# A change to a kernel

A Trainium2 kernel in Tile. Each change is traced through the code before it is run; then its result is given, and at the end why.

## The inputs

From the reference program:

~~~python
kernel_name = 'mk_cond_resid_d1_seqx_r2_324d77'
_drawn_inputs = setup_inputs
def setup_inputs(seed: int=0):
    np.random.seed(seed)
    _w = jnp.asarray
    def _rec_inputs():
        import jax
        import jax.numpy as jnp
        _rk = jax.random.key(seed)
        x = 7.22e-05 + 1 * jax.random.normal(jax.random.fold_in(_rk, 1), (16, 512, 1024), jnp.float32)
        _lenS = 512 - jax.random.randint(jax.random.fold_in(_rk, 7), (16,), 0, max(1, 512 // 4) + 1, jnp.int32)
        _lenS2 = 512 - jax.random.randint(jax.random.fold_in(_rk, 8), (16,), 0, max(1, 512 // 4) + 1, jnp.int32)
        cond_2048 = jax.random.bernoulli(jax.random.fold_in(_rk, 11), 0.5063, (16, 1024)).astype(jnp.float32)
        return (x, cond_2048)
    x, cond_2048 = _rec_inputs()
    def _L0_cond_setup():
        import jax, jax.numpy as jnp
        import numpy as np
        NH = 8
        NEG = -1e+30
        key = jax.random.key(seed)
        k1, k2, k3, k4 = jax.random.split(key, 4)
        B, D, T = (4, 512, 1024)
        x = jax.random.normal(k1, (B, D, T), dtype=jnp.float32)
        mask = jax.random.randint(k2, (B, T), 0, 2).astype(jnp.float32)
        lim = float(np.sqrt(6.0 / (D + D)))
        Wq = jax.random.uniform(k3, (D, D), dtype=jnp.float32, minval=-lim, maxval=lim)
        Wo = jax.random.uniform(k4, (D, D), dtype=jnp.float32, minval=-lim, maxval=lim)
        return {'x': x, 'mask': mask, 'Wq': Wq, 'Wo': Wo}
    _L0_cond_all = _L0_cond_setup()
    _L0_cond_in = {k: v for k, v in _L0_cond_all.items() if k in ('Wq', 'Wo')}
    del _L0_cond_all
    return {'x': x, 'cond_2048': cond_2048, 'L0_cond_Wq': _L0_cond_in['Wq'], 'L0_cond_Wo': _L0_cond_in['Wo']}
def setup_inputs(seed=0):
    import zlib
    import numpy as np
    out = dict(_drawn_inputs(seed))
    spreads = {}
    factors = {}
    for name, (base, spread) in spreads.items():
        noise = np.random.default_rng([zlib.crc32(name.encode()), seed]).standard_normal(out[name].shape)
        drawn = base * np.exp(spread * noise) if base else spread * noise
        out[name] = jnp.asarray(drawn.astype(out[name].dtype))
    for name, factor in factors.items():
        out[name] = (out[name] * factor).astype(out[name].dtype)
    return out
~~~

## The kernel

This version passes the check below. Parts that the changes do not touch are left out, as marked.

~~~python
from contextlib import ExitStack, contextmanager
import numpy as np
import concourse.bacc as bacc
import concourse.bass as bass
import concourse.tile as tile
from concourse import mybir
from concourse.bass_utils import run_bass_kernel_spmd
from concourse.masks import make_identity
F32 = mybir.dt.float32
F32R = mybir.dt.float32r
F16 = mybir.dt.float16
I32 = mybir.dt.int32
AF = mybir.ActivationFunctionType
ALU = mybir.AluOpType
AX = mybir.AxisListType
PS = bass.MemoryType.PSUM
P = 128
D = 512
T = 1024
H = 8
DK = 64
NP = H // 2
DC = D // P
TB = T // P
SCALE = 0.125
NEG = -1.0e30
C = 544
CT = C - 512
CQ = C + 2
# ... lines 30 to 34 left out
SX = 256.0
SW = 4096.0
XMAX = 32768.0
WMAX = 16384.0
HPO = 300
FIRST = {544: 40, 528: 54, 512: 0}
class Fast:
    def __init__(self, ctx, tc, x, x_nat, mask_t, wq_t, wo_t, out):
# ... lines 43 to 49 stand in the diff
        self.one = pool("one", 1)
        self.dram = pool("dram", 8, space=bass.MemoryType.DRAM)
        self.ps_m = pool("ps_m", 2, space=PS)
        self.begun = ExitStack()
        self.ps_0 = self.begun.enter_context(tc.tile_pool(name="ps_0", bufs=2, space=PS))
        self.ps_w = self.begun.enter_context(tc.tile_pool(name="ps_w", bufs=1, space=PS))
        self.context_out, self.left, self.read, self.spots, self.spot_reads = None, [], [], False, []
        self.main = lambda: pool("ps_s", 1, space=PS).tile([P, 6, 512], F32, tag="s", name="pss")
        self.st = {}
# ... lines 59 to 64 left out
        self.src = {"q": wq_t, "o": wo_t}
        self.setup(mask_t)
    def sb(self, shape, dt, tag, bufs=1):
        return self.one.tile(shape, dt, tag=tag, bufs=bufs, name=tag)
    def pm(self, shape):
        return self.ps_m.tile(shape, F32, tag="m", name="pm")
    def setup(self, mask_t):
        nc, const = self.nc, self.const
        B = self.B
        fixed = self.fixed = lambda name, shape, dt=F32: const.tile(shape, dt, name=name)
        self.mt = fixed("mt", [P, B, TB])
        nc.sync.dma_start(out=self.mt, in_=mask_t)
        self.tri = fixed("tri", [P, P], F16)
        nc.vector.memset(self.tri, 1.0)
        nc.gpsimd.affine_select(out=self.tri, in_=self.tri, pattern=[[1, P]], compare_op=ALU.is_gt, fill=0.0,
                                base=0, channel_multiplier=-1)
        self.on16 = fixed("on16", [P, P], F16)
        nc.vector.memset(self.on16, 1.0)
        def iota(name, shape, pattern, base=0, mult=0, dt=F32):
            t = fixed(name, shape, dt)
            nc.gpsimd.iota(t, pattern=pattern, base=base, channel_multiplier=mult,
                           allow_small_or_imprecise_dtypes=True)
            return t
        self.tok = iota("tok", [P, TB], [[P, TB]], 0, 1)
        self.kk = iota("kk", [P, NB - 1], [[P, NB - 1]], P, 0)
        self.ionb = iota("ionb", [P, NB], [[1, NB]], 0, 0)
        self.io128 = iota("io128", [P, P], [[1, P]], 0, 0, F16)
        self.ident = fixed("ident", [P, P])
        make_identity(nc, self.ident)
        self.slot5 = iota("slot5", [P, 5], [[P, 5]], 0, 1)
        self.row = iota("row", [P, C - NMIN], [[1, C - NMIN]], NMIN, 0)
        self.n = fixed("n", [P, B])
        self.lo = fixed("lo", [P, B, TB], F16)
        self.oht = fixed("oht", [P, B, TB, NB], F16)
        self.hit = fixed("hit", [P, B, 5])
# ... lines 100 to 114 stand in the diff
        nc.vector.tensor_reduce(self.quad, self.ident.rearrange("p (r t) -> p r t", r=HG), AX.X, ALU.add)
# ... lines 116 to 122 stand in the diff
            nc.gpsimd.memset(t, 0.0)
        self.two = fixed("two", [P, DK], F16)
        nc.vector.tensor_tensor(self.two, self.ident[:, :DK], self.ident[:, DK:], ALU.add)
        self.big = fixed("big", [P, self.B + 2 * DC])
        self.par = fixed("par", [P, 2])
        nc.vector.tensor_tensor(self.par, self.quad[:, 0:2], self.quad[:, 2:4], ALU.add)
        self.low = fixed("low", [P, 1])
        nc.vector.tensor_reduce(self.low, self.ident.rearrange("p (r k t) -> p k r t", r=HG, k=2)[:, 1], AX.XY, ALU.add)
        self.sign = fixed("sign", [P, 1])
        nc.vector.tensor_scalar(self.sign, self.low, -2.0, 1.0, ALU.mult, ALU.add)
    def load(self, name, c, half=None, after=None):
        if name not in self.w:
            self.w[name] = tuple(self.fixed("w" + name + k, [P, DC, D], F16) for k in "hl")
        cols = slice(0, D) if half is None else slice(half * D // 2, (half + 1) * D // 2)
        raw = self.sb([P, D], F32, "xa", 13)[:, cols]
        self.once(self.nc.sync.dma_start(out=raw, in_=self.src[name][c * P:(c + 1) * P, cols]), after)
        self.raw[name, c, half] = raw, cols
    def split(self, name, c, half=None):
        nc = self.nc
        raw, cols = self.raw[name, c, half]
        hi, lo = (w[:, c, cols] for w in self.w[name])
# ... lines 144 to 152 stand in the diff
        key = self.sb([P, B], F32, "sc", 3)
# ... lines 154 to 190 stand in the diff
        NC = B * TB
        bs = slice(b0, b1)
        n = self.n[:, bs]
        mb, mh = self.act
        pr = self.pm([P, B, TB])
        nc.tensor.matmul(pr, lhsT=self.tri, rhs=mh, start=True, stop=False)
        for s in range(1, TB):
            nc.tensor.matmul(pr[:, :, s:], lhsT=self.on16, rhs=mh[:, :, :TB - s], start=False, stop=(s == TB - 1))
        pn = self.pm([P, B])
        for j in range(TB):
            self.pe = nc.tensor.matmul(pn, lhsT=self.on16, rhs=mh[:, :, j], start=(j == 0), stop=(j == TB - 1)).ins
        nc.vector.tensor_copy(n, pn)
        base = self.sb([P, B, TB], F32, "sc", 3)
        nc.vector.tensor_tensor(base, self.tok.unsqueeze(1).broadcast_to([P, B, TB]), pr, ALU.subtract)
        nc.vector.tensor_tensor(base, base, n.unsqueeze(2).broadcast_to([P, B, TB]), ALU.add)
        slot = self.sb([P, NC], F32, "sc", 3)
        s3 = slot.rearrange("p (b j) -> p b j", j=TB)
        nc.vector.tensor_tensor(s3, pr, base, ALU.subtract)
        nc.vector.tensor_tensor(s3, s3, mb, ALU.mult)
        nc.vector.tensor_tensor(s3, s3, base, ALU.add)
        far = self.sb([P, NC], F32, "tmp", 2)
        kept = self.kept[b0]
        nc.vector.tensor_scalar(far, slot, float(kept), float(5 * P - kept), ALU.is_ge, ALU.mult)
        nc.vector.tensor_tensor(slot, slot, far, ALU.add)
        ge = self.sb([P, NC, NB - 1], F16, "c", 4)
        nc.vector.tensor_tensor(ge, slot.unsqueeze(2).broadcast_to([P, NC, NB - 1]),
                                self.kk.unsqueeze(1).broadcast_to([P, NC, NB - 1]), ALU.is_ge)
        hi = self.sb([P, NC], F32, "tmp", 2)
        nc.vector.tensor_reduce(hi, ge, AX.X, ALU.add)
        nc.vector.scalar_tensor_tensor(self.lo[:, bs].rearrange("p b j -> p (b j)"), hi, -float(P), slot, ALU.mult, ALU.add)
        oh = self.sb([P, NC, NB], F16, "c", 4)
        nc.vector.tensor_tensor(oh, hi.unsqueeze(2).broadcast_to([P, NC, NB]),
                                self.ionb.unsqueeze(1).broadcast_to([P, NC, NB]), ALU.is_equal)
        for b in range(B):
            nc.vector.tensor_tensor(self.oht[:, b0 + b], oh[:, b * TB:(b + 1) * TB, :],
                                    self.tok.unsqueeze(2).broadcast_to([P, TB, NB]), ALU.mult)
    def facts(self, b0, b1):
        self.facts_sums(b0, b1)
        self.facts_end(b0, b1)
    def facts_sums(self, b0, b1):
        nc = self.nc
        B = b1 - b0
        bs = slice(b0, b1)
        n, ok = self.n[:, bs], self.ok[:, bs]
        nc.vector.tensor_tensor(self.hit[:, bs], self.slot5.unsqueeze(1).broadcast_to([P, B, 5]),
                                n.unsqueeze(2).broadcast_to([P, B, 5]), ALU.is_lt)
        nc.vector.tensor_tensor(self.npad[:, bs], self.cap[:, bs], n, ALU.subtract)
        t = self.sb([P, B], F32, "sc", 3)
        nc.vector.tensor_scalar(ok, n, float(NMIN), None, ALU.is_ge)
        nc.vector.tensor_tensor(t, n, self.cap[:, bs], ALU.is_le)
        nc.vector.tensor_tensor(ok, ok, t, ALU.mult)
        mb = self.sb([P, B, TB], F32, "sc", 3)
        nc.vector.tensor_scalar(mb, self.mt[:, bs], 0.5, None, ALU.is_gt)
        nc.vector.tensor_tensor(mb, self.mt[:, bs], mb, ALU.is_equal)
        e = self.sb([P, B], F32, "sc", 3)
        nc.vector.tensor_reduce(e, mb, AX.X, ALU.add)
        eh = self.sb([P, B], F16, "eh")
        nc.vector.tensor_copy(eh, e)
        self.whole_masks = eh
    def facts_end(self, b0, b1):
        nc = self.nc
        B = b1 - b0
        ok = self.ok[:, b0:b1]
        t = self.sb([P, B], F32, "sc", 3)
        pe = self.pm([P, B])
        nc.tensor.matmul(pe, lhsT=self.on16, rhs=self.whole_masks, start=True, stop=True)
        nc.vector.tensor_scalar(t, pe, float(T), None, ALU.is_equal)
        nc.vector.tensor_tensor(ok, ok, t, ALU.mult)
    def hot(self, b):
        nc = self.nc
        ol = self.st[b]["ol"] = self.sb([P, TB, P], F16, "tmp", 2)
        lo = self.lo[:, b]
        nc.vector.tensor_tensor(ol, self.io128.unsqueeze(1).broadcast_to([P, TB, P]),
                                lo.unsqueeze(2).broadcast_to([P, TB, P]), ALU.is_equal)
    def index(self, b):
        nc = self.nc
        s = self.st[b]
        ol = s["ol"]
        pi = self.spot(NB)
# ... lines 270 to 276 stand in the diff
            group = self.group[b]
            if b == group[-1] and self.kept[b] > 512:
                s["tails"] = self.sb([P, 1], I32, "tails", 3)
                for k, o in enumerate(group):
                    nc.vector.tensor_copy(s["tails"][k * CT:(k + 1) * CT], self.st[o]["idx"][:CT, 4:5])
            s["hr"] = self.sb([P, C - NMIN], F32, "hr", 2)
            A = s["A"] = self.wide[b]
            s["hr"] = s["hr"][:, :A - NMIN]
            nc.vector.tensor_scalar(s["hr"], self.row[:, :A - NMIN], self.n[:, b:b + 1], None, ALU.is_lt)
            s["nh"] = self.sb([P, C - NMIN], F32, "nh", 3)[:, :A - NMIN]
            nc.vector.tensor_scalar(s["nh"], self.row[:, :A - NMIN], self.n[:, b:b + 1], None, ALU.is_ge)
    @contextmanager
    def behind(self, *ins):
        with ExitStack() as st:
            for i in ins:
                st.enter_context(self.tc.issue_after(i))
            yield
    def once(self, dma, after):
        if after is not None:
            self.tc.add_manual_dep(dma.ins, after.name,
                                   mybir.DependencyInfo(mybir.DependencyClass.Sync, mybir.DependencyReason.DATA),
                                   reason="other transfers come first")
    def warm(self, n):
        t = self.ps_w.tile([P, 4, P], F32, tag="av", name="warm")
        with self.behind(self.pe):
            for _ in range(n):
                self.nc.tensor.matmul(t, lhsT=self.on16, rhs=self.on16.unsqueeze(1).broadcast_to([P, 4, P]), start=True, stop=True)
# ... lines 304 to 316 left out
    def post(self, transfer, before=None, urgent=True):
# ... lines 318 to 338 left out
    def rows(self, idx, tile):
        n = idx.shape[0]
        with self.behind(*self.pool):
            dma = self.nc.gpsimd.indirect_dma_start(out=tile[:n], out_offset=None, in_=self.x,
                                                    in_offset=bass.IndirectOffsetOnAxis(ap=idx, axis=0))
        self.once(dma, self.beat)
# ... lines 345 to 348 left out
    def gather_now(self, b, j):
        s = self.st[b]
        if j < 4:
            s["xa"].append(self.rows(s["idx"][:, j:j + 1], self.sb([P, D], F32, "xa", 13)))
        else:
# ... lines 354 to 364 stand in the diff
        with self.behind(*self.exp):
# ... lines 366 to 373 stand in the diff
        self.st[b]["xm"].append(t)
    def xsplit(self, dst, src, scaled=False):
        nc = self.nc
        with self.tc.high_priority(offset=HPO):
            if scaled:
                nc.vector.tensor_copy(self.xh[dst], src)
                self.xs = nc.vector.tensor_tensor(self.xl[dst], src, self.xh[dst], ALU.subtract).ins
            else:
                nc.scalar.activation(self.xh[dst], src, AF.Copy, scale=SX)
                self.xs = nc.vector.scalar_tensor_tensor(self.xl[dst], src, SX, self.xh[dst], ALU.mult, ALU.subtract).ins
    def range_x(self, b, c):
# ... lines 385 to 391 stand in the diff
        k = self.B + DC * "qo".index(name) + c
        self.nc.vector.tensor_reduce(self.big[:, k:k + 1], self.w[name][0][:, c, :], AX.X, ALU.max, apply_absolute_value=True)
    def ranges(self):
        nc, B = self.nc, self.B
        ok = self.sb([P, B + 2 * DC], F16, "okr")
# ... lines 397 to 401 left out
        nc.vector.tensor_reduce(least, pe, AX.X, ALU.min)
        nc.vector.tensor_scalar(least, least, float(P), None, ALU.is_equal)
        nc.vector.tensor_scalar(self.ok, self.ok, least, None, ALU.mult)
    def xt(self, b, k):
        nc, s = self.nc, self.st[b]
        A = s["A"]
        n = P if k < 4 else A - 512
        if n:
            x = s["xa"][k] if k < 4 else s["xt"]
            if b == 0:
                pt = self.ps_0.tile([P, 2, D], F32, tag="s", name="pss")[:, 0, :DC * n].rearrange("p (c n) -> p c n", c=DC)
            else:
                pt = self.pm([P, DC, n])
            for c in range(DC):
                self.pe = nc.tensor.transpose(pt[:, c, :], x[:n, c * P:(c + 1) * P], self.ident[:n, :n]).ins
# ... lines 417 to 433 stand in the diff
            s["q"] = self.sb([P, DC, CQ], F32, "q")
        A = s["A"]
        cols = slice(0, A // 2) if g == 0 else slice(A // 2, A + 2)
        pq = self.pm([P, A // 2 + 2])[:, :cols.stop - cols.start]
        wh, wl = self.w["q"]
        k = 0
        for c in range(DC):
            for w, xx in ((wh, self.xh), (wh, self.xl), (wl, self.xh)):
                self.beat = nc.tensor.matmul(pq, lhsT=w[:, c, e * P:(e + 1) * P], rhs=xx[:, c, cols],
                                             start=(k == 0), stop=(k == 3 * DC - 1)).ins
                k += 1
        with self.tc.high_priority(offset=HPO):
            nc.scalar.activation(s["q"][:, e, cols], pq, AF.Copy, scale=1.0 / (SX * SW))
# ... lines 447 to 452 stand in the diff
        q = s["q"][:, e, :A]
        full = self.sb([P, 3, C], F16, "hl", 2)
        hl = full[:, :, :A]
        nc.vector.tensor_copy(hl[:, 0, :], q)
        nc.vector.tensor_tensor(hl[:, 1, :], q, hl[:, 0, :], ALU.subtract)
        self.last_hl = nc.vector.tensor_copy(hl[:, 2, :], hl[:, 0, :]).ins
        S = C if A > 512 else A
# ... lines 460 to 462 left out
        xx = self.sb([P, 4, C], F16, "xx", 5)[:, :, :S]
        def spread():
            lo, up = slice(0, DK), slice(DK, P)
# ... lines 466 to 471 left out
    def squares(self, v, dst, act=False, first=False):
        nc = self.nc
        sq = self.sb([P, H, DK], F32, "tmp", 2)[:, :v.shape[1]]
        if act:
            i = nc.scalar.activation(sq, v, AF.Square).ins
            if first:
                self.exp = [i]
        else:
            nc.vector.tensor_tensor(sq, v, v, ALU.mult)
        nc.vector.tensor_reduce(dst, sq, AX.X, ALU.add)
    def value(self, b, e):
        nc, s = self.nc, self.st[b]
        if e == 0:
            s["sd"] = self.sb([P, DC, H], F32, "sd")
        pv = self.pm([P, 4, P])
        for k in range(4):
            if b == 0:
                nc.tensor.transpose(pv[:, k, :], s["q"][:, e, k * P:(k + 1) * P], self.ident)
            else:
                for h in range(2):
                    nc.tensor.matmul(pv[:, k, h * DK:(h + 1) * DK], lhsT=s["xx"][e][:, 2 * h, k * P:(k + 1) * P],
                                     rhs=self.two, start=True, stop=True)
        v = self.sb([P, 4, P], F32, "v", 6)
        with self.tc.high_priority(offset=HPO):
            nc.scalar.copy(v, pv)
        s["v"].append(v)
        self.squares(v.rearrange("p k (h d) -> p (k h) d", h=2), s["sd"][:, e, :], e < 2 if b == 0 else e == 0, b == 0)
    def tail_copy(self, b, g):
# ... lines 500 to 502 left out
        self.nc.scalar.copy(self.qt.rearrange("p k r t -> p k (r t)").rearrange("p k (r t) -> p k r t", t=n),
                            s["q"][:, 2 * g:2 * g + 2, 512:512 + n].unsqueeze(2).broadcast_to([P, 2, r, n]))
    def value_tail(self, b, g):
# ... lines 506 to 543 left out
        with self.tc.high_priority(offset=HPO):
# ... lines 545 to 549 left out
        s["at"] = self.spotted(nc.tensor.matmul(pb, lhsT=m.broadcast_to([P, P]), rhs=self.ident[:, :HG], start=True, stop=True)).ins
        nm = self.sb([P, HG + 1], F32, "nm", 4)
        with self.tc.high_priority(offset=HPO):
# ... lines 553 to 567 left out
    def means(self, b):
        nc, s = self.nc, self.st[b]
        s["mq"] = self.sb([P, DC], F32, "mq", 3)
        nc.vector.tensor_scalar(s["mq"], s["q"][:, :, s["A"]], SX, None, ALU.mult)
    def tail_scores(self, b, p):
        nc, s = self.nc, self.st[b]
        A = s["A"]
# ... lines 575 to 599 left out
    def scores(self, b, p, u):
        nc, s = self.nc, self.st[b]
        A = s["A"]
# ... lines 603 to 607 left out
        first = FIRST[A]
# ... lines 609 to 612 left out
        for j, (k, i, at) in enumerate(places):
# ... lines 614 to 640 left out
        for j in (3, 0, 1, 2):
            k, i, at = places[j]
# ... lines 643 to 649 left out
    def attend(self, b, p, after=None):
        nc, s = self.nc, self.st[b]
        A = s["A"]
# ... lines 653 to 655 left out
        first = []
        exps = self.left if after else []
        for g in (1, 0):
            cols = slice(g * CH, (g + 1) * CH)
            for i in range(3, -1, -1):
                for k in (1, 0):
# ... lines 662 to 667 left out
                    first = first or [mm.ins]
        self.pend = b, p, pav, exps
        self.spot_reads = []
    def attend_tail(self):
# ... lines 672 to 674 left out
        A = s["A"]
# ... lines 676 to 683 left out
        with self.tc.high_priority(offset=HPO):
# ... lines 685 to 689 left out
    def recip_sums(self, b, p):
        nc, s = self.nc, self.st[b]
        hs, g = slice(2 * p, 2 * p + 2), p // 2
# ... lines 693 to 695 left out
        nc.vector.tensor_tensor(m[:, :, :4], s["z"][:, hs, :],
                                corr[:, p % 2 * 2:p % 2 * 2 + 2].unsqueeze(2).broadcast_to([P, 2, 4]), ALU.subtract)
        n = s["A"] - 512
        for h in range(2 if n else 0):
            q = (2 * p + h) % HG
            rows = slice(q * CT, q * CT + n)
            nc.vector.tensor_tensor(m[:n, h, 4:5], s["zt"][rows, g:g + 1], corr[rows, HG:], ALU.subtract)
        nc.vector.tensor_scalar(r, r, 1e-35, 1.0 / SX, ALU.max, ALU.mult)
        nc.vector.reciprocal(r, r)
        nc.vector.tensor_tensor(m, m, self.hit[:, b, :].unsqueeze(1).broadcast_to([P, 2, 5]), ALU.mult)
    def recip_rows(self, b, p):
# ... lines 707 to 713 left out
        with self.tc.high_priority(offset=HPO):
# ... lines 715 to 717 left out
        A = s["A"]
        rb = self.sb([P, C], F32, "rb", 2)[:, :A]
        for k in range(2):
            nc.sync.dma_start(out=rb[k * DK:(k + 1) * DK, :], in_=rd[5 * k:5 * k + 5, :].rearrange("k t -> (k t)")[:A]
                              .unsqueeze(0).broadcast_to([DK, A]))
        s.setdefault("rb", {})[p] = rb
    def norm_part(self, b, p, cols):
        nc, s = self.nc, self.st[b]
        c = s["c"][p][:, cols]
        self.once(nc.vector.tensor_tensor(c, c, s["rb"][p][:, cols], ALU.mult), self.beat)
        n = max(cols.start, NMIN)
        if n < cols.stop:
            t = s["c"][p][:, n:cols.stop]
            nc.vector.scalar_tensor_tensor(t, s["nh"][:, n - NMIN:cols.stop - NMIN], s["mq"][:, p:p + 1], t, ALU.mult, ALU.add)
        ch, cl = s["ch"][:, p, cols], s["cl"][:, p, cols]
        nc.vector.tensor_copy(ch, c)
        nc.vector.tensor_tensor(cl, c, ch, ALU.subtract)
    def norm(self, b, p):
# ... lines 736 to 739 left out
        if p == 0:
            s["ch"] = self.sb([P, NP, 512], F16, "ch", 2) if b < self.B - 1 else self.xh[:, :, :512]
            s["cl"] = self.sb([P, NP, 512], F16, "cl", 2) if b < self.B - 1 else self.xl[:, :, :512]
            if self.kept[b] > 512:
                if k == 0:
# ... lines 745 to 756 stand in the diff
        nc.vector.scalar_tensor_tensor(c[:, NMIN:A], s["nh"], s["mq"][:, p:p + 1], c[:, NMIN:A], ALU.mult, ALU.add)
        ch, cl = s["ch"][:, p, :], s["cl"][:, p, :]
        nc.vector.tensor_copy(ch, c[:, :512])
        nc.vector.tensor_tensor(cl, c[:, :512], ch, ALU.subtract)
        if self.kept[b] > 512:
# ... lines 762 to 764 left out
    def product(self, ch, cl, cols, po=None, es=range(DC)):
        nc = self.nc
        if po is None:
            po = self.pm([P, D])
        wh, wl = self.w["o"]
        for e in es:
            for k, (a, w) in enumerate(((ch, wh), (ch, wl), (cl, wh))):
# ... lines 772 to 775 left out
    def plus(self, x, po):
        return self.nc.vector.scalar_tensor_tensor(x, po, 1.0 / (SX * SW), x, ALU.mult, ALU.add).ins
    def project(self, b, i, *part):
        s = self.st[b]
        po = self.product(s["ch"], s["cl"], slice(i * P, (i + 1) * P), *part)
        x = s["xa"][i]
        with self.tc.high_priority(offset=HPO):
# ... lines 783 to 788 left out
    def late_now(self, b, j, tag, bufs):
        s = self.st[b]
        idx = s["tails"][:len(self.group[b]) * CT] if j == 4 else s["idx"][:P if j < 8 else T - self.kept[b] - 3 * P, j:j + 1]
        s.setdefault("xi", {})[j] = self.rows(idx, self.sb([P, D], F32, tag, bufs)), idx
    def project_tail(self, b, *part):
# ... lines 794 to 797 left out
        po = self.product(*s["ct"], slice(0, m), *part)
        if m > n:
            us = self.sb([P, D], F32, "tmp", 2)
            nc.scalar.activation(us[n:m], po[n:m], AF.Copy, scale=1.0 / (SX * SW))
# ... lines 802 to 805 left out
    def project_means(self, b):
# ... lines 807 to 809 left out
        m = self.sb([P, 2, NP, n], F16, "um")
        for k, o in enumerate(group):
            mq = self.st[o]["mq"]
            nc.vector.tensor_copy(m[:, 0, :, k], mq)
            nc.vector.tensor_tensor(m[:, 1, :, k], mq, m[:, 0, :, k], ALU.subtract)
        po = self.product(m[:, 0], m[:, 1], slice(0, n))
        us = self.sb([P, D], F32, "tmp", 2)
        nc.scalar.activation(us[:n], po[:n], AF.Copy, scale=1.0 / (SX * SW))
# ... lines 818 to 821 left out
        for k, row in enumerate(rows):
# ... lines 823 to 826 left out
    def rest(self, b, j):
        s = self.st[b]
        def add():
# ... lines 830 to 838 left out
    def scatter_now(self, idx, x):
# ... lines 840 to 842 left out
        self.once(dma, self.beat)
        i = dma.ins
        self.tc.declare_no_dep(i, group="scatter", reason="the slots of all batches are different rows")
# ... lines 846 to 848 left out
    def last(self, b):
# ... lines 850 to 858 left out
        chunk = lambda i: slice(i * P, (i + 1) * P)
        self.recip_sums(b, 3)
        self.product(s["ch"], s["cl"], chunk(0), pos[0], range(2))
# ... lines 862 to 864 left out
        self.product(s["ch"], s["cl"], chunk(0), pos[0], range(2, 3))
        for i in (1, 2):
            self.product(s["ch"], s["cl"], chunk(i), pos[i], range(3))
        self.product(s["ch"], s["cl"], chunk(3), pos[3], range(1))
        half = s["A"] // 2
        self.norm_part(b, 3, slice(0, half))
        self.read = []
        for i in (0, 1):
            self.project(b, i, pos[i], range(3, DC))
        self.norm_part(b, 3, slice(half, 2 * half))
        self.product(s["ch"], s["cl"], chunk(3), pos[3], range(1, 3))
        for i in (2, 3):
            self.project(b, i, pos[i], range(3, DC))
    def run(self, flag):
        B = self.B
        L = lambda f, *a: lambda: f(*a)
        S = [(p, i) for p in range(NP) for i in range(4)]
# ... lines 882 to 884 left out
        def xt(n):
            return [(0.45, L(self.xt, n, c)) for c in range(4)] + [(0.25, L(self.xt, n, 4))]
        def query(n, e, g):
            u = [(1.37, L(self.query, n, e, g))]
            return u + [(0, L(self.qsplit, n, e))] if g else u
        def value(n, e):
            return [(0.45, L(self.value, n, e))]
# ... lines 892 to 898 left out
            for k, b in enumerate(g):
                self.group[b] = g
                rests.setdefault(min(e + 1 + (k if e < B - 3 else k // 2), B - 1), []).append(b)
            tails[e + 1] = e
        for b in range(2):
# ... lines 904 to 915 stand in the diff
        for k in range(2 * DC):
            self.sum_half(0, k)
        with self.behind(self.st[0]["at"]):
# ... lines 919 to 925 stand in the diff
            self.xt(0, k)
            self.warm(2)
        for c in range(DC):
            self.load("q", c, 1, self.pe)
        def index1():
            with self.behind(self.last_xs):
                self.hot(1)
                self.index(1)
        g1 = [(0, L(self.gather, 1, j)) for j in range(5)]
        def rest1():
            with self.behind(self.last_xx):
                for k in range(DC, 2 * DC):
                    self.load_half(1, k)
        def shift0():
            with self.tc.high_priority(offset=HPO):
                self.shift(0, 0)
        first = query(0, 0, 0) + xt(0)[3:] + [(0, L(self.facts, 0, 2))] + query(0, 1, 0) + query(0, 0, 1)
# ... lines 943 to 949 stand in the diff
        with self.behind(self.st[0]["top"]):
            for _, f in query(0, 1, 1)[1:] + query(0, 2, 1)[1:]:
                f()
        first_top = self.st[0]["top"]
        self.begun.close()
        self.ps = self.main()
        def apart(f, *a):
            def run():
                with self.behind(first_top):
                    f(*a)
# ... lines 960 to 970 stand in the diff
        todo, carry = [], []
        if True:
            stack = ExitStack()
            for b in range(B + 1):
                o, n = b - 1, b + 1
                if b == 1:
                    self.spots = True
                    stack.enter_context(self.tc.manual_schedule(engines={mybir.EngineType.PE}))
# ... lines 979 to 993 left out
                vt = lambda o, g: [(0.25, L(self.value_tail, o, g))] if self.wide[o] > 512 else []
                pk, tp, bt = ((lambda o, g, f=f, c=c: [(c, L(f, o, g))]) for f, c in ((self.peaks, 0), (self.top, 0.1), (self.bottom, 0.1)))
                new = [g for g in groups if b == g[0] - 2], [g for g in groups if b == g[0] - 1]
                if n < B:
                    q, x, v = (lambda e, g: query(n, e, g)), xt(n)[2 if b == 0 else 0:], (lambda e: [(0.25, L(self.value, n, e))])
                    tc, tv = ((lambda g, f=f, c=c: [(c, L(f, n, g))]) for f, c in ((self.tail_copy, 0), (self.value_tail, 0.25)))
                    rng = [(0, L(self.range_x, n, c)) for c in range(DC)]
                    ahead = b + 2 < B
                    hot, index = ([(c, L(f, b + 2))] if ahead else [] for f, c in ((self.hot, 0), (self.index, 0.2)))
                    take = [(0, L(self.gather, b + 2, j)) for j in range(5 if self.wide[b + 2] > 512 else 4)] if ahead else []
                    if self.wide[n] == 512:
                        tc = tv = lambda g: []
                    if b:
# ... lines 1007 to 1009 left out
                        plan = {(0, 0): sums + x[:2], (0, 1): x[2:4],
                                (3, 0): rows + x[4:] + q(0, 0) + second, (3, 1): carry + pre + q(0, 1),
                                (5, 1): value(b, 3) + vt(b, 1) + pk(b, 1), (6, 0): post,
                                (7, 0): third + q(1, 0), (7, 1): q(1, 1) + tp(b, 1) + P_(0) + bt(b, 1), (8, 0): tc(0) + v(0) + end + rng[:2],
                                (10, 0): tv(0) + tail + q(2, 0), (11, 0): hot + rng[2:],
                                (12, 0): q(2, 1), (12, 1): index + P_(1) + v(1), (13, 0): take[:3],
                                (14, 1): rest + pk(n, 0), (16, 0): P_(2) + take[3:], (16, 1): q(3, 0) + tp(n, 0) + q(3, 1),
                                (17, 0): bt(n, 0) + v(2) + tc(1) + [(0, L(self.means, n))]}
                        carry = P_(3)
                    else:
                        m = sums + x + pk(b, 1)
                        for g in new[0]:
                            m += [(0, permute), (0, L(self.active, *g))]
# ... lines 1023 to 1025 left out
                        m += hot + q(1, 0) + q(1, 1) + tc(0) + v(0) + index + take
                        m += rng[:2] + tv(0) + rng[2:] + q(2, 0) + v(1)
                        m += q(2, 1) + pk(n, 0) + tp(n, 0) + q(3, 0) + bt(n, 0)
                        m += q(3, 1) + v(2) + tc(1) + [(0, L(self.means, n))]
                    if b == 0:
                        k = next(k for k, (c, f) in enumerate(m) if f is index[0][1])
                        for c in range(DC):
                            m.insert(k + 1 + 3 * c, (0, L(self.split, "o", c)))
                else:
# ... lines 1035 to 1040 left out
                    plan = {(0, 0): sums, (1, 1): second, (3, 0): rows + carry + value(b, 3) + pk(b, 1),
# ... lines 1042 to 1045 left out
                if b == 0:
                    m = begin + m
                if b + 2 < B:
                    self.start(b + 2)
                    for c in range(DC):
                        at = 3 * c + (0 if b else 4)
                        free.setdefault(at, []).append(L(self.load_all, b + 2, c, None if b else first_top))
                        free.setdefault(at + 4, []).append(L(self.sum_half, b + 2, c))
# ... lines 1054 to 1056 left out
                share = [(0, 0) if i is None else ((0, 0.3), (0.4, 0.4), (1.3, 1.3), (1.2, 1.2))[i] for _, i in S]
# ... lines 1058 to 1071 left out
                for st, (p, i) in enumerate(S):
# ... lines 1073 to 1075 left out
                    if i is not None and i % 2 == 0:
                        self.scores(b, p, i // 2)
                    fill(st, 0)
                    if i == 0:
                        for f in todo:
                            f(self.last_xt if p == 0 and b + 1 < B else self.beat)
                        if p % 2 == 0 and (b or p) and self.wide[b] > 512:
                            self.tail_scores(b, p // 2)
# ... lines 1084 to 1090 stand in the diff
                    fill(st, 1)
                    if i == 3:
                        todo.append(lambda after=None, b=b, p=p: self.attend(b, p, after))
                        if p < 3:
                            free.setdefault(st + 1, []).append(L(self.recip_sums, b, p))
# ... lines 1096 to 1101 left out
        self.nc.vector.tensor_reduce(bad, self.ok[0:1, :], AX.X, ALU.add)
        self.nc.vector.tensor_scalar(flag, bad, -1.0, float(B), ALU.mult, ALU.add)
def general_batch(tc, pools, consts, b, x, mask, out):
# ... lines 1105 to 1107 left out
    bs = bass.ds(b, 1)
    xt = big.tile([P, TB, D], F32, name="g_xt")
    nc.sync.dma_start(out=xt, in_=x[bs].rearrange("o (j p) d -> p (o j) d", p=P))
    cm = big.tile([P, T], F32, name="g_cm")
    nc.scalar.dma_start(out=cm, in_=mask[bs].broadcast_to([P, T]))
# ... lines 1113 to 1115 left out
    neg = big.tile([P, T], F32, name="g_neg")
    nc.vector.tensor_scalar(neg, cm, -1.0, -NEG, ALU.add, ALU.mult)
    xT = big.tile([P, DC, T], F32, name="g_xT")
    for c in range(DC):
        for g in range(2):
            pt = ps_t.tile([P, 4, P], F32, name="g_pt")
            for k in range(4):
                nc.tensor.transpose(pt[:, k, :], xt[:, 4 * g + k, c * P:(c + 1) * P], ident)
            nc.vector.tensor_copy(xT[:, c, g * 512:(g + 1) * 512], pt.rearrange("p k t -> p (k t)"))
    qT = big.tile([P, DC, T], F32, name="g_qT")
# ... lines 1126 to 1138 left out
    for i in range(TB):
        ctx = wrk.tile([P, D], F32, name="g_ctx")
        for h in range(H):
            r0, e = (h % 2) * DK, h // 2
            ps = ps_s.tile([P, T], F32, name="g_ps")
# ... lines 1144 to 1146 left out
            lg = wrk.tile([P, T], F32, name="g_lg")
            nc.vector.scalar_tensor_tensor(lg, ps, SCALE, cm, ALU.mult, ALU.mult)
            nc.vector.tensor_tensor(lg, lg, neg, ALU.add)
            nc.vector.tensor_scalar(lg, lg, rm[:, i:i + 1], None, ALU.mult)
# ... lines 1151 to 1198 left out
def attention_kernel(tc, x, x_nat, mask_t, mask, wq_t, wo_t, out):
    nc = tc.nc
    B = x.shape[0] // T
    with tc.tile_pool(name="flag", bufs=1) as fp:
# ... lines 1203 to 1207 left out
        with tc.If(bad > 0):
            first = nc.vector.memset(flag, 0)
            for i in fast.scatters:
                tc.add_manual_dep(first.ins, i.name, mybir.DependencyInfo(mybir.DependencyClass.Sync, mybir.DependencyReason.DATA),
# ... lines 1212 to 1214 left out
    B = x.shape[0]
# ... lines 1216 to 1231 left out
    B, d, t = x.shape
    return np.ascontiguousarray(np.transpose(r.results[0]["y_out"].reshape(B, t, d), (0, 2, 1)))
~~~

## The check

Each version is built for the chip and then run in the instruction-level simulator with its race detector on. The run must end, and the outputs must be finite and agree with the reference within bounds. A version can fail by a data race, a semaphore race, a deadlock, NaN or inf, wrong values, a read of memory that it has not written, or a refusal by the build. The simulator fills memory that was never written with NaN and refuses most reads of bytes that still belong to an earlier tile. Tile gives a tile its slot at its first write; tiles of one tag take their slots in the order in which the code first writes them, while other ready work may be reordered; a deadlock over slots is found when the kernel is built.

## Change 1, to the kernel above

~~~diff
--- before.py
+++ after.py
@@ -43,7 +43,7 @@
         self.tc, self.nc = tc, tc.nc
         self.x, self.x_nat, self.out = x, x_nat, out
         self.B = B = x.shape[0] // T
-        self.wide = [C if b < 5 else 528 if b < B - 2 else 512 for b in range(B)]
+        self.wide = [512 if b in (0, B - 2, B - 1) else C if b < 5 else 528 for b in range(B)]
         self.kept = [C if b < B - 2 else 512 for b in range(B)]
         pool = lambda name, bufs, **k: ctx.enter_context(tc.tile_pool(name=name, bufs=bufs, **k))
         self.const = pool("const", 1)
@@ -100,15 +100,19 @@
         self.npad = fixed("npad", [P, B])
         self.ok = fixed("ok", [P, B])
         self.cap = fixed("cap", [P, B])
-        for a in sorted(set(self.wide)):
-            k = self.wide.index(a)
-            nc.gpsimd.memset(self.cap[:, k:k + self.wide.count(a)], float(a))
-        self.later16 = fixed("later16", [P, B - 2, TB], F16)
-        self.at16 = fixed("at16", [P, B - 2, B - 2], F16)
-        self.base = fixed("base", [P, B - 2])
-        self.first_row = fixed("first_row", [1, B - 2], I32)
+        nc.gpsimd.memset(self.cap, float(C))
+        for a in (528, 512):
+            nc.gpsimd.memset(self.cap[:, self.wide.index(a, 1):], float(a))
+        nc.gpsimd.memset(self.cap[:, 0:1], float(self.wide[0]))
+        self.given16 = fixed("given16", [P, B, TB], F16)
+        self.act16 = fixed("act16", [P, B, TB], F16)
+        self.rank = fixed("rank", [P, B])
+        self.base = fixed("base", [P, B])
+        self.first_row = fixed("first_row", [1, B], I32)
         self.qt = fixed("qt", [P, 2, HG, CT])
-        self.number = iota("number", [P, B - 2], [[1, B - 2]], 2, 0)
+        self.number = iota("number", [P, B], [[1, B]], 0, 0)
+        self.place = iota("place", [P, B], [[1, B]], -1, 0)
+        nc.gpsimd.memset(self.place[:, 0:1], float(B - 1))
     def setup2(self):
         nc, fixed = self.nc, self.fixed
         self.quad = fixed("quad", [P, HG])
@@ -116,7 +120,7 @@
         self.xh = fixed("xh", [P, DC, CQ], F16)
         self.xl = fixed("xl", [P, DC, CQ], F16)
         for t in (self.xh, self.xl):
-            nc.gpsimd.memset(t[:, :, C + 1:], 0.0)
+            nc.gpsimd.memset(t[:, :, self.wide[0]:self.wide[0] + 2], 0.0)
         self.rcol = [fixed("rcol%d" % k, [P, P]) for k in range(2)]
         self.smcol = [fixed("smcol%d" % k, [P, P]) for k in range(2)]
         for t in self.rcol + self.smcol:
@@ -144,9 +148,9 @@
         nc.scalar.activation(hi, raw, AF.Copy, scale=SW)
         nc.vector.scalar_tensor_tensor(lo, raw, SW, hi, ALU.mult, ALU.subtract)
     def order(self):
-        nc, B = self.nc, self.B - 2
-        mh = self.later16
-        nc.vector.tensor_scalar(mh, self.mt[:, 2:], 0.5, None, ALU.is_gt)
+        nc, B = self.nc, self.B
+        mh = self.given16
+        nc.vector.tensor_scalar(mh, self.mt, 0.5, None, ALU.is_gt)
         pn = self.pm([P, B])
         for j in range(TB):
             nc.tensor.matmul(pn, lhsT=self.on16, rhs=mh[:, :, j], start=(j == 0), stop=(j == TB - 1))
@@ -154,37 +158,32 @@
         nc.vector.scalar_tensor_tensor(key, pn, 32.0, self.number, ALU.mult, ALU.add)
         more = self.sb([P, B, B], F16, "c", 4)
         nc.vector.tensor_tensor(more, key.unsqueeze(1).broadcast_to([P, B, B]), key.unsqueeze(2).broadcast_to([P, B, B]), ALU.is_gt)
-        rank = self.sb([P, B], F32, "sc", 3)
-        nc.vector.tensor_reduce(rank, more, AX.X, ALU.add)
-        nc.vector.tensor_scalar(rank, rank, 2.0, None, ALU.add)
-        at = self.at16
-        nc.vector.tensor_tensor(at, rank.unsqueeze(1).broadcast_to([P, B, B]), self.number.unsqueeze(2).broadcast_to([P, B, B]),
-                                ALU.is_equal)
-        who = self.sb([P, B, B], F16, "c", 4)
-        nc.vector.tensor_tensor(who, at, self.number.unsqueeze(1).broadcast_to([P, B, B]), ALU.mult)
-        nc.vector.tensor_reduce(self.base, who, AX.X, ALU.add)
-        nc.vector.tensor_copy(self.first_row, self.base[0:1, :])
-        nc.vector.tensor_scalar(self.base, self.base, float(T), None, ALU.mult)
-    def permute(self):
-        nc, B = self.nc, self.B - 2
-        at, mh = self.at16, self.later16
-        each = self.sb([P, B, TB, B], F16, "ch", 2)
-        nc.vector.tensor_tensor(each, at.unsqueeze(2).broadcast_to([P, B, TB, B]),
-                                mh.rearrange("p b j -> p j b").unsqueeze(1).broadcast_to([P, B, TB, B]), ALU.mult)
+        nc.vector.tensor_reduce(self.rank, more, AX.X, ALU.add)
+    def placed(self, b0, b1):
+        B, n = self.B, b1 - b0
+        at = self.sb([P, n, B], F16, "c", 4)
+        self.nc.vector.tensor_tensor(at, self.rank.unsqueeze(1).broadcast_to([P, n, B]),
+                                     self.place[:, b0:b1].unsqueeze(2).broadcast_to([P, n, B]), ALU.is_equal)
+        return at
+    def permute(self, b0, b1):
+        nc, B, n = self.nc, self.B, b1 - b0
+        at, mh = self.placed(b0, b1), self.given16
+        each = self.sb([P, n, TB, B], F16, "ch", 2)
+        nc.vector.tensor_tensor(each, at.unsqueeze(2).broadcast_to([P, n, TB, B]),
+                                mh.rearrange("p b j -> p j b").unsqueeze(1).broadcast_to([P, n, TB, B]), ALU.mult)
         with nc.allow_low_precision(reason="one of the terms is 0 or 1, the others are 0"):
-            nc.vector.tensor_reduce(self.later16, each, AX.X, ALU.add)
+            nc.vector.tensor_reduce(self.act16[:, b0:b1], each, AX.X, ALU.add)
+    def sources(self, b0, b1):
+        nc, B, n = self.nc, self.B, b1 - b0
+        base = self.base[:, b0:b1]
+        who = self.placed(b0, b1)
+        nc.vector.tensor_tensor(who, who, self.number.unsqueeze(1).broadcast_to([P, n, B]), ALU.mult)
+        nc.vector.tensor_reduce(base, who, AX.X, ALU.add)
+        nc.vector.tensor_copy(self.first_row[:, b0:b1], base[0:1, :])
+        nc.vector.tensor_scalar(base, base, float(T), None, ALU.mult)
     def active(self, b0, b1):
-        nc = self.nc
-        if b0:
-            mh = self.later16[:, b0 - 2:b1 - 2]
-            self.act = mh, mh
-            return
-        B = b1 - b0
-        mb = self.sb([P, B, TB], F32, "sc", 3)
-        nc.vector.tensor_scalar(mb, self.mt[:, b0:b1], 0.5, None, ALU.is_gt)
-        mh = self.sb([P, B, TB], F16, "mh")
-        nc.vector.tensor_copy(mh, mb)
-        self.act = mb, mh
+        mh = self.act16[:, b0:b1]
+        self.act = mh, mh
     def slots(self, b0, b1):
         nc = self.nc
         B = b1 - b0
@@ -270,7 +269,7 @@
         for j in range(TB):
             self.pe = self.spotted(nc.tensor.matmul(pi, lhsT=ol[:, j, :], rhs=self.oht[:, b, j, :], start=(j == 0), stop=(j == TB - 1))).ins
         s["idx"] = self.sb([P, NB], I32, "idx", 7)
-        base = float(b * T) if b < 2 else self.base[:, b - 2:b - 1]
+        base = self.base[:, b:b + 1]
         i = s["at"] = nc.vector.tensor_scalar(s["idx"], pi, base, None, ALU.add).ins
         self.spot_reads += [i] * self.spots
         with self.behind(i):
@@ -354,11 +353,17 @@
             s["xt"] = self.rows(s["idx"][:s["A"] - 512, 4:5], self.sb([P, D], F32, "xt"))
     def start(self, b):
         s = self.st[b] = {"xa": [], "xx": [], "v": [], "c": [], "nm": [], "corr": [], "xm": []}
-        s["ms2"] = self.sb([P, 2 * DC], F32, "ms2", 2)
+        s["ms2"] = self.sb([P, 2 * DC], F32, "ms2", 3)
+    def source(self, b):
+        self.st[b]["row"] = self.nc.values_load(self.first_row[0:1, b:b + 1], engines=[mybir.EngineType.SP], min_val=0,
+                                                max_val=self.B - 1, skip_runtime_bounds_check_because="a rank's batch is one of all")
     def load_half(self, b, k, after=None):
         c, h = k // 2, k % 2
+        if k == 0:
+            self.source(b)
         t = self.sb([P, T // 2], F32, *((("xm", 2), ("ub", 3), ("xi", 8), ("xi", 8))[k // 2 if b < 2 else 0]))
-        self.once(self.nc.sync.dma_start(out=t, in_=self.x_nat[b, c * P:(c + 1) * P, h * T // 2:(h + 1) * T // 2]), after)
+        src = self.x_nat[bass.ds(self.st[b]["row"], 1), c * P:(c + 1) * P, h * T // 2:(h + 1) * T // 2].rearrange("o p t -> (o p) t")
+        self.once(self.nc.sync.dma_start(out=t, in_=src), after)
         self.st[b]["xm"].append(t)
     def sum_half(self, b, k):
         s = self.st[b]
@@ -366,8 +371,7 @@
             self.nc.scalar.activation(s["xm"][k], s["xm"][k], AF.Copy, accum_out=s["ms2"][:, k:k + 1])
     def load_all(self, b, c, after=None):
         if c == 0:
-            self.st[b]["row"] = self.nc.values_load(self.first_row[0:1, b - 2:b - 1], engines=[mybir.EngineType.SP], min_val=0,
-                                                    max_val=self.B - 1, skip_runtime_bounds_check_because="a rank's batch is one of all")
+            self.source(b)
         t = self.sb([P, T], F32, "xm", 2)
         src = self.x_nat[bass.ds(self.st[b]["row"], 1), c * P:(c + 1) * P, :].rearrange("o p t -> (o p) t")
         self.once(self.nc.sync.dma_start(out=t, in_=src), after)
@@ -385,7 +389,7 @@
         nc, s = self.nc, self.st[b]
         if c == 0:
             s["top4"] = self.sb([P, DC], F32, "top4", 2)
-        nc.vector.tensor_reduce(s["top4"][:, c:c + 1], self.xh[:, c, :s["A"] + 1], AX.X, ALU.max, apply_absolute_value=True)
+        nc.vector.tensor_reduce(s["top4"][:, c:c + 1], self.xh[:, c, :s["A"] + 1 + (b == 1)], AX.X, ALU.max, apply_absolute_value=True)
         if c == DC - 1:
             nc.vector.tensor_reduce(self.big[:, b:b + 1], s["top4"], AX.X, ALU.max)
     def range_w(self, name, c):
@@ -417,17 +421,17 @@
             self.last_xt = self.pe
             self.xsplit((slice(None), slice(None), slice(k * P, k * P + n)), pt)
             self.last_xs = self.xs
-        if k == 4:
-            if b and A < self.wide[b - 1]:
+        if k == 4 and b:
+            if b == 2 or b > 2 and A < self.wide[b - 1]:
                 for t in (self.xh, self.xl):
                     nc.gpsimd.memset(t[:, :, A + 1:A + 2], 0.0)
-            ms = self.sb([P, DC], F32, "ms", 2)
-            m = s["ms2"].rearrange("p (c h) -> p c h", h=2)
-            if b < 2:
-                with self.behind(s["at"]):
+            for o, col in ((0, A + 1), (1, A)) if b == 1 else ((b, A),):
+                ms = self.sb([P, DC], F32, "ms", 2)
+                m = self.st[o]["ms2"].rearrange("p (c h) -> p c h", h=2)
+                if b == 1:
                     nc.vector.tensor_tensor(ms, m[:, :, 0], m[:, :, 1], ALU.add)
-            nc.vector.tensor_scalar(ms, ms if b < 2 else s["ms2"][:, :DC], SX / T, None, ALU.mult)
-            self.xsplit((slice(None), slice(None), A), ms, True)
+                nc.vector.tensor_scalar(ms, ms if b == 1 else self.st[o]["ms2"][:, :DC], SX / T, None, ALU.mult)
+                self.xsplit((slice(None), slice(None), col), ms, True)
     def query(self, b, e, g):
         nc, s = self.nc, self.st[b]
         if e == 0 and g == 0:
@@ -447,6 +451,12 @@
         if g:
             q = s["q"][:, e, NMIN:A]
             nc.vector.tensor_tensor(q, q, s["hr"], ALU.mult)
+            if b == 1:
+                o = self.st[0]
+                if e == 0:
+                    o["mq"] = self.sb([P, DC], F32, "mq", 3)
+                nc.vector.tensor_scalar(o["mq"][:, e:e + 1], s["q"][:, e, A + 1:A + 2], SX, None, ALU.mult)
+                o["mqs"] = e + 1
     def qsplit(self, b, e):
         nc, s = self.nc, self.st[b]
         A = s["A"]
@@ -745,12 +755,15 @@
                     s["ct"] = self.sb([P, NP, P], F16, "cth"), self.sb([P, NP, P], F16, "ctl")
                 else:
                     s["ct"] = self.st[b - 1]["ct"]
+        if p == (0 if b else NP - 1) and self.kept[b] > 512:
+                assert b or s["mqs"] == DC
                 th, tl = s["ct"]
                 k += len(group) * CT
                 nc.vector.tensor_copy(th[:, :, k], s["mq"])
                 nc.vector.tensor_tensor(tl[:, :, k], s["mq"], th[:, :, k], ALU.subtract)
         A = s["A"]
         c = s["c"][p]
+        assert b or s["mqs"] > p
         if A < self.kept[b]:
             nc.vector.tensor_copy(c[:, A:], s["mq"][:, p:p + 1].broadcast_to([P, C - A]))
         self.once(nc.vector.tensor_tensor(c[:, :A], c[:, :A], s["rb"][p], ALU.mult), self.beat)
@@ -904,12 +917,16 @@
             self.start(b)
         for c in range(DC):
             self.load("q", c, 0)
+        with self.tc.high_priority(offset=HPO):
+            self.order()
+            self.permute(0, 2)
         self.active(0, 2)
         self.slots(0, 2)
+        self.sources(0, 2)
         self.warm(9)
         self.hot(0)
         self.index(0)
-        for j in range(5):
+        for j in range(4):
             self.gather(0, j)
         for k in range(2 * DC):
             self.load_half(0, k)
@@ -919,7 +936,7 @@
             for c in range(DC):
                 self.split("q", c, 0)
             with self.tc.high_priority(offset=HPO):
-                self.order()
+                self.sources(2, B)
             self.setup2()
         self.warm(14)
         for k in range(3):
@@ -943,7 +960,7 @@
         first += [(0, index1)] + value(0, 0) + g1[:1] + query(0, 1, 1)[:1] + g1[1:2]
         first += [(0, L(self.split, "q", c, 1)) for c in range(DC)]
         first += [(0, lambda k=k: self.load_half(1, k, self.last_xt)) for k in range(DC)] + [(0, rest1)]
-        first += value(0, 1) + [(0, L(self.tail_copy, 0, 0)), (0, L(self.value_tail, 0, 0))] + query(0, 2, 0) + g1[2:3] + query(0, 2, 1)[:1] + g1[3:4]
+        first += value(0, 1) + query(0, 2, 0) + g1[2:3] + query(0, 2, 1)[:1] + g1[3:4]
         first += [(0, L(self.sum_half, 1, k)) for k in range(3)] + [(0, shift0)]
         for _, f in first:
             f()
@@ -960,11 +977,10 @@
             return run
         def permute():
             with self.behind(self.last_hl):
-                self.permute()
+                self.permute(2, B)
         self.paced = True
         begin = g1[4:] + [(1.5, lambda: None)] + query(0, 3, 0) + value(0, 2) + query(0, 3, 1)
-        begin += [(0, L(self.tail_copy, 0, 1)), (0, L(self.means, 0))] + xt(1)[:2] + value(0, 3)
-        begin += [(0.25, L(self.value_tail, 0, 1))]
+        begin += xt(1)[:2] + value(0, 3)
         begin += [(0, L(self.load, "o", c, None, first_top)) for c in range(DC)]
         begin += [(0, apart(self.range_x, 0, c)) for c in range(DC)]
         groups = [(2, 4), (4, 8), (8, 11), (11, B - 2), (B - 2, B)]
@@ -1084,7 +1100,7 @@
                         if todo:
                             self.attend_tail()
                         todo = []
-                    if b == 0 and p == 0 and i == 2:
+                    if b == 0 and p == 0 and i == 2 and self.wide[b] > 512:
                         self.tail_scores(b, 0)
                     for _ in range(1 + (i in (0, 2, 3)) if b < B - 2 else -(-len(self.urgent + self.spare) // (N - st))):
                         self.issue()
~~~

### Trace

**Step 1. The diff in order.**
- `wide`: slot 0 becomes 512, slots 1 to 4 are 544, 5 to 13 are 528, 14 and 15 are 512. `kept` is unchanged.
- `setup`: new `cap` fills. `given16`, `act16`, `rank` and `place` replace `later16` and `at16`. `base`, `first_row` and `number` grow to B.
- `setup2`: the zeroed columns of `xh` and `xl` become 512:514.
- `order`, `placed`, `permute`, `sources`, `active`: all 16 batches are ranked. Tags `c`, `sc` and `ch` are used, and tag `mh` is gone.
- `index`: `base` is always an SBUF column.
- `start`, `source`, `load_half`, `load_all`: `ms2` gets 3 slots, and slots 0 and 1 load through a register.
- `range_x`, `xt`, `query`: the mean of slot 0 moves to column A+1 of slot 1.
- `norm`: the `th`/`tl` mean column of slot 0 is written at p = 3, with two asserts.
- `run`: new early calls; tail work and `means` of slot 0 are removed.

**Step 2. `cap` and `place`.** `wide.index(528, 1)` is 5 and `wide.index(512, 1)` is 14. So columns 0:16 get 544, 5: gets 528, 14: gets 512, and column 0 gets 512. That equals `wide`. `place` is -1, 0, ..., 14 with entry 0 overwritten by 15. Slot 0 takes the batch of fewest ones, slot 1 the largest. The overlapping memsets are tile accesses, so Tile orders them.

**Step 3. Is the ranking a permutation?** The key is `pn*32 + number` with number 0 to 15, distinct and exact in fp32. `more[i, o]` is key[o] > key[i], and its sum is a rank from 0 to 15. `placed` compares `rank` over o with `place` over i, which gives one 1 per row. `who` multiplies that by `number`, at most 15 and exact in F16, and reduces into F32 `base`. `first_row` is copied from `base[0:1, :]` before `base` is multiplied by T, so it holds the batch number and `base` the token base. The shapes are [P,2,16] and [P,14,16], and the destinations [P,2] and [P,14] agree.

**Step 4. Mask order.** `permute(0, 2)` multiplies [P,2,8,16] and reduces to `act16[:, 0:2]` inside `allow_low_precision`. `permute(2, B)` uses 14*8*16*2 = 3584 bytes of tag `ch`, whose other tile is 4*512*2 = 4096 bytes. `active` returns slices of `act16`, and `permute` precedes it in code for (0, 2) and, through `m += [(0, permute), (0, L(self.active, *g))]`, for later groups. `given16` is no longer overwritten, so the second `permute` reads raw masks. In `slots`, `mb` is now F16 for slots 0 and 1; `tensor_tensor` converts inputs to fp32, as the Trainium skill's VectorE page says of its compute.

**Step 5. Are `base` and `first_row` written before being read?** `sources(0, 2)` stands before `index(0)` and before `load_half(0, 0)`. `sources(2, B)` stands before the loop's `load_all(2, ...)` and the `index` of slot 2. `index(1)` reads column 1, written by the first call. In `load_half`, `if k == 0: self.source(b)` sets `row` before its first use, for slot 0 and again for slot 1. The load reads one batch through `bass.ds(row, 1)`, whose rearranged view is [128, 512], the shape of `t`. The SP register load waits on VectorE work that needs only the mask DMA issued in `setup`, so no cycle arises there.

**Step 6. Slot 0 at width 512: which columns exist?** `query(0, e, 1)` reads columns 256:514. Columns 0:512 come from `xt(0, 0..3)`, and 512:514 from the memset. `xt(0, 4)` has n = 0, and `if k == 4 and b` is false, so it touches no missing `xt` or `ms`. `range_x(0)` reads 513 columns. The gather of j = 4 for slot 0 is gone, and the printed reader of `s["xt"]`, in `xt`, is not reached for slot 0. The tail's residual uses `tails`, built from `idx[:CT, 4:5]`, which still exists.

**Step 7. Columns of slot 1.** A = 544: tokens fill 0:544, the loop `((0, 545), (1, 544))` writes both means, and `query` reads 272:546. CQ is 546 and `pq` has 274 columns. `range_x(1)` reads 546 columns, all written. At slot 2 column 545 is zeroed by the memset; slots 3 and 4 keep it. At slot 5, 528 < 544 zeroes column 529; at slot 14, 512 < 528 zeroes 513. Slots 6 to 13 and 15 inherit those zeros.

**Step 8. `ms2` lifetime.** Slot 0's sums must live until `xt(1, 4)`, while `start(2)` at b = 0 already brings a third tile. At most three are live, and `bufs` is 3. The fourth comes at b = 1, after `xt(1, 4)` was placed in b = 0. The two `ms` tiles fit tag `ms` with 2 slots.

**Step 9. Slot 0's `mq`.** Each `query(1, e, 1)` writes column e from `s["q"][:, e, 545]`, a column the `scalar.activation` just above covers; the `hr` multiply stops at A. The scale SX matches `means`. First writes stay in the order slot 0, slot 1, slot 2, so tag `mq` with 3 slots sees the former sequence. `norm(0, p)` needs column p: could it be emitted too early? `assert b or s["mqs"] > p` would stop the build. The pacing lines are partly left out, so the exact step cannot be counted. `q(0, ·)` of slot 1 is presumably in the unshown lines 1023 to 1025. The assert does turn a misplaced read into a refusal, not into stale data.

**Step 10. The mean column of the tail.** At p = 0 of slot 0, `ct` is made; at p = 3, `th[:, :, k]` is written from the full `mq`. The deeper indentation is one legal block. `group` and `k` come from lines left out, before the p == 0 test, because the old body used both. For slots above 0 the block still runs at p = 0. Rows 512:544 of slot 0 take `mq` through `c[:, A:]`, the branch that width 528 already exercises.

**Step 11. Removed tail work.** `recip_sums(0)` has n = 0, so its tail loop is empty. Column 4 is multiplied by `hit`, zero for n at most 512. `tail_scores(0, 0)` is guarded, and the other call has `self.wide[b] > 512`. `vt` is also guarded. `hl` uses S = 512, and `FIRST[512]` exists.

**Step 12. Slots of tag `c`.** `permute(2, B)` now takes a `c` tile amid the loop, where `slots` takes two more. Each is consumed by the next VectorE lines and does not wait on `norm`. Attention tiles, if they share the tag, wait on a `norm` whose `mq` producer the assert places earlier in code. No cycle shows in the printed lines.

**Step 13. Space and fallback.** Per partition the constants gain about what `later16`, `at16` and `mh` give back. If a count exceeds its cap, `ok` falls and the general path recomputes, so rank placement alone cannot give wrong values.

**Step 14. Weighing.** No printed line yields a fault. The riskiest new access is `norm(0, p)` reading a column produced by the next slot's query; `assert b or s["mqs"] > p` closes it. The remaining doubt is unseen pacing, which would appear as a build refusal, and slot-0 handling in omitted lines. The forecast is a pass.

Verdict before the run: it passes the check (chance of passing: 79 in 100).

### Result

The version passed the check.

## Why change 1 passed

A near version read memory that it had not written, or went out of bounds:

~~~text
RuntimeError: Attempt to read data for sbuf tensor first_row_115 (id: 28) accessed memory that's uninitialized
~~~

From that version to this one:

~~~diff
--- before.py
+++ after.py
@@ -160,10 +160,13 @@
         nc.vector.tensor_tensor(more, key.unsqueeze(1).broadcast_to([P, B, B]), key.unsqueeze(2).broadcast_to([P, B, B]), ALU.is_gt)
         nc.vector.tensor_reduce(self.rank, more, AX.X, ALU.add)
+    def placed(self, b0, b1):
+        B, n = self.B, b1 - b0
+        at = self.sb([P, n, B], F16, "c", 4)
+        self.nc.vector.tensor_tensor(at, self.rank.unsqueeze(1).broadcast_to([P, n, B]),
+                                     self.place[:, b0:b1].unsqueeze(2).broadcast_to([P, n, B]), ALU.is_equal)
+        return at
     def permute(self, b0, b1):
         nc, B, n = self.nc, self.B, b1 - b0
-        at, mh = self.sb([P, n, B], F16, "c", 4), self.given16
-        self.at16 = at
-        nc.vector.tensor_tensor(at, self.rank.unsqueeze(1).broadcast_to([P, n, B]), self.place[:, b0:b1].unsqueeze(2).broadcast_to([P, n, B]),
-                                ALU.is_equal)
+        at, mh = self.placed(b0, b1), self.given16
         each = self.sb([P, n, TB, B], F16, "ch", 2)
         nc.vector.tensor_tensor(each, at.unsqueeze(2).broadcast_to([P, n, TB, B]),
@@ -173,7 +176,7 @@
     def sources(self, b0, b1):
         nc, B, n = self.nc, self.B, b1 - b0
-        who = self.sb([P, n, B], F16, "c", 4)
         base = self.base[:, b0:b1]
-        nc.vector.tensor_tensor(who, self.at16, self.number.unsqueeze(1).broadcast_to([P, n, B]), ALU.mult)
+        who = self.placed(b0, b1)
+        nc.vector.tensor_tensor(who, who, self.number.unsqueeze(1).broadcast_to([P, n, B]), ALU.mult)
         nc.vector.tensor_reduce(base, who, AX.X, ALU.add)
         nc.vector.tensor_copy(self.first_row[:, b0:b1], base[0:1, :])
@@ -933,4 +936,6 @@
             for c in range(DC):
                 self.split("q", c, 0)
+            with self.tc.high_priority(offset=HPO):
+                self.sources(2, B)
             self.setup2()
         self.warm(14)
@@ -974,5 +979,4 @@
             with self.behind(self.last_hl):
                 self.permute(2, B)
-                self.sources(2, B)
         self.paced = True
         begin = g1[4:] + [(1.5, lambda: None)] + query(0, 3, 0) + value(0, 2) + query(0, 3, 1)
~~~

The easiest place to break was the register load of a slot's batch number: `source(b)` calls `values_load` on `first_row[0:1, b:b + 1]`, so `tensor_copy(self.first_row[:, b0:b1], base[0:1, :])` must stand earlier in the code for those columns. For slots 0 and 1, `self.sources(0, 2)` precedes `load_half`. For the rest, `self.sources(2, B)` now stands before `setup2`, ahead of the loop whose `load_all(2, 0, ...)` reads column 2.

In the near version that call sat inside the `permute` closure, which the loop queues at b = 0 behind `sums + x + pk(b, 1)`, while `load_all` for slot 2 is entered in `free` from step 4. Its run reported `first_row_115` read uninitialized. The message does not name the column; column 2, read before the late `sources`, is likely.

The early call is possible because `placed` recomputes the match from `rank` and `place`. The near `sources` took `self.at16`, which before the second `permute` held only the match for slots 0 and 1. The deciding rule is write before read in code order, taken from the code and the message. The passing kernel before the change had `order()` fill `first_row` at this same early point.

On a chip. No chip run of this version is shown, and a pass in the simulator leaves that open.

The trace in hindsight. The forecast was right. Step 5 decided it: `sources(2, B)` "stands before the loop's `load_all(2, ...)`". Three steps contain false words. Step 4 says that `active` "returns slices of `act16`"; it stores them in `self.act` and returns nothing. Step 5 says the VectorE work "needs only the mask DMA"; it also needs the matmuls into `pn` and the GpSimd `iota` tiles, and still no cycle follows. Step 11 says "`hl` uses S = 512"; `hl` is `full[:, :, :A]` with A = 512, and S sizes `xx`. Step 9 guessed where slot 1's first queries stand, and step 12 left the users of tag `c` open. The pass shows that both asserts held and that the build found no slot deadlock. Step 14 ranked `mq` as riskiest, whereas the near run broke on `first_row`.

To carry over. When a register-addressed load is extended to more slots, or the producer of its index is split by slot range, check for each range that the index write is emitted before the first `values_load` of it, and that intermediates shared between the split calls still hold that range.
